# A change to a kernel

A Trainium2 kernel in raw Bass. Each change is traced through the code before it is run; then its result is given, and at the end why.

## The kernel

This version passes the check below. Parts that the changes do not touch are left out, as marked.

~~~python
from contextlib import ExitStack
import concourse.bass as bass
from concourse import mybir
F32 = mybir.dt.float32
BF16 = mybir.dt.bfloat16
ALU = mybir.AluOpType
ACT = mybir.ActivationFunctionType
AX = mybir.AxisListType
ET = mybir.EngineType
EPS = 1e-5
def perceiver_kernel(nc, x, ctx_in, Wq, bq, Wk, bk, Wv, bv, Wo, bo, g0, b0, g1, b1,
                     w_q, b_q, w_k, b_k, W1, fb1, W2, fb2, Wr, br, out):
    NB, SQ, D = x.shape
    SK = ctx_in.shape[1]
    H, DH = 16, D // 16
    P = 128
    KD = D // P
    NT = NB * SQ // P
    T = NB * SQ
    KT = -(-SK // P)
    KL = SK - (KT - 1) * P
    CH = 4
# ... lines 23 to 29 stand in the diff
    NKP = 2 * NC
    QR = 6 * DH
# ... lines 32 to 37 stand in the diff
    QD = w_q.shape[0]
    def width(c):
# ... lines 40 to 45 stand in the diff
            return ctx.enter_context(nc.sbuf_tensor(name, shape, dt))
        def sem(name):
            return ctx.enter_context(nc.semaphore(name))
        bank = [ctx.enter_context(nc.psum_tensor(f"bank{n}", [P, 512], F32)) for n in range(8)]
        bkT = [bank[0], bank[1]]
# ... lines 51 to 56 stand in the diff
        ident = sb("ident", [P, P])
        identb = sb("identb", [P, P], BF16)
        wq_sb = sb("wq_sb", [P, KD, D])
        wk_sb = sb("wk_sb", [P, KD, D])
        wv_sb = sb("wv_sb", [P, KD, D])
        wo_sb = sb("wo_sb", [P, KD, D])
        wkv = sb("wkv", [P, KD, D])
        bqc = sb("bqc", [P, KD])
        bqs = sb("bqs", [P, KD])
        bkc = sb("bkc", [P, KD])
        rows = sb("rows", [P, 7, D])
        bkv = sb("bkv", [P, D])
        x_sb = sb("x_sb", [P, NT, D])
        xn = sb("xn", [P, NT, D])
        xnT = sb("xnT", [P, KD, T])
        qtok = sb("qtok", [P, NT, D])
# ... lines 73 to 77 left out
        half = sb("half", [P, NT])
# ... lines 79 to 91 left out
        cx = ab("cx", [P, KT, D])
        cxT = ab("cxT", [P, KD, SK])
        kp = [ab(f"kp{n}", [P, KD, SK], BF16) for n in range(3)]
        res = ab("res", [P, RR, CH * P])
        kst = ab("kst", [KR, H, SK], BF16)
        qst = ab("qst", [QR, H, T], BF16)
        qb = ab("qb", [KR, H, SQ], BF16)
        vaug = ab("vaug", [P, KT, H, VW])
        osb = ab("osb", [P, H // 4 * P])
# ... lines 101 to 104 left out
        qf = setup_sb("qf", [P, KD, T])
        qp = [setup_sb(f"qp{n}", [P, KD, T], BF16) for n in range(3)]
        setup.close()
        prob = ab("prob", [P, RP, CH * P])
        mx = ab("mx", [P, H // 2, NC])
        nm = ab("nm", [P, NPJ])
        nr = ab("nr", [P, NPJ])
        mpt = ab("mpt", [P, NPJ, 4], BF16)
# ... lines 113 to 125 left out
        gT = sb("gT", [E_, T])
        acc = sb("acc", [P, NT, D])
        w1_sb = [sb(f"w1_sb{n}", [P, KD, F_]) for n in range(2)]
        w2_sb = [sb(f"w2_sb{n}", [P, FT, D]) for n in range(2)]
        hT = sb("hT", [P, FT, T])
# ... lines 131 to 136 stand in the diff
        s_var = sem("s_var")
        s_pow = sem("s_pow")
        s_half = sem("s_half")
        s_xn = sem("s_xn")
        s_xtr = sem("s_xtr")
# ... lines 142 to 146 left out
        s_bqs = sem("s_bqs")
        s_qps = sem("s_qps")
        s_qf = sem("s_qf")
        s_qtp = sem("s_qtp")
        s_qt = sem("s_qt")
        s_qparts = sem("s_qparts")
        l_qw = sem("l_qw")
# ... lines 154 to 160 stand in the diff
        s_k2 = sem("s_k2")
        s_k3 = sem("s_k3")
        l_kw = [sem(f"l_kw{g}") for g in range(2)]
        l_kst = [sem(f"l_kst{g}") for g in range(2)]
        s_qb = sem("s_qb")
        s_v = sem("s_v")
        s_vev = sem("s_vev")
        s_ms = sem("s_ms")
        s_mx = sem("s_mx")
        s_mp = sem("s_mp")
        s_mstep = sem("s_mstep")
        s_rec = sem("s_rec")
        s_mtr = sem("s_mtr")
        s_mrow = sem("s_mrow")
        s_st = sem("s_st")
        s_exp = sem("s_exp")
        s_pv = sem("s_pv")
        s_ocp = sem("s_ocp")
        s_otr = sem("s_otr")
        s_oev = sem("s_oev")
# ... lines 181 to 221 left out
        def link(dve, ins):
            chain[0] += 1
            ins.then_inc(s_chain, 1)
            dve.wait_ge(s_chain, chain[0])
        def layernorm(dve, dst, src, done=None):
            for t in range(NT):
                ins = dve.bn_stats(st[:, t, :], src[:, t, :])
            link(dve, ins)
            for t in range(NT):
                ins = dve.bn_aggr(mv[:, t, :], st[:, t, :])
# ... lines 232 to 240 left out
            for t in range(NT):
                ins = dve.tensor_scalar(dst[:, t, :], src[:, t, :], mv[:, t, 0:1], rstd[:, t:t + 1],
# ... lines 243 to 325 left out
        def tail_pe(pe):
# ... lines 327 to 336 left out
            for t in range(NT):
                for k in range(KD):
                    mm = pe.matmul(bank[2 + t // 2][:, (t % 2) * D:(t % 2 + 1) * D], xnT[:, k, t * P:(t + 1) * P],
                                   wo_sb[:, k, :], start=(k == 0 and t % 2 == 0), stop=(k == KD - 1),
                                   skip_group_check=True)
# ... lines 342 to 405 left out
        def tail_dve(dve):
# ... lines 407 to 431 left out
            for half in range(2):
                r = slice(half * SQ, (half + 1) * SQ)
                ins = dve.tensor_tensor(pblk[r, :, r], sc[r, :, :],
# ... lines 435 to 437 left out
            for n in range(2):
                dve.wait_ge(s_att, n + 1)
                ins = dve.tensor_tensor(x_sb[:, 2 * n:2 * n + 2, :], bank[2 + n][:, :].rearrange(
# ... lines 441 to 461 left out
            dve.tensor_tensor(gates[:, :, :], gates[:, :, :], r4[:, :].unsqueeze(2).broadcast_to(wide),
                              ALU.mult).then_inc(s_gate, 1)
            dve.wait_ge(s_b2, 1)
            for n in range(2):
                ins = dve.tensor_tensor(acc[:, 2 * n:2 * n + 2, :], bank[6 + n][:, :].rearrange(
                    "p (t d) -> p t d", t=2), x_sb[:, 2 * n:2 * n + 2, :], ALU.add)
            ins.then_inc(s_acc, 1)
            for e in range(E_):
                dve.wait_ge(s_y, FT * (e + 1))
                dve.wait_ge(s_acc, e + 1)
                for t in range(NT):
                    ins = dve.scalar_tensor_tensor(
                        out=acc[:, t, :], in0=bank[4 + 2 * (e % 2) + t // 2][:, (t % 2) * D:(t % 2 + 1) * D],
                        scalar=gates[:, t, e:e + 1], in1=acc[:, t, :], op0=ALU.mult, op1=ALU.add)
                ins.then_inc(s_acc, 1)
        block = ctx.enter_context(nc.Block())
        def proj_order():
            order = []
            for c in range(NC):
                order += [("t", c * KD + kt) for kt in range(KD)]
                if c:
                    order.append(("k", c - 1))
# ... lines 484 to 500 stand in the diff
                    order.append(("b", UG + w))
# ... lines 502 to 513 stand in the diff
            with nc.Fori(1, NB, engines=(eng_type,)) as i:
# ... lines 515 to 526 stand in the diff
            sp.dma_start(wqk[:, 0, :], w_q).then_inc(l_small, 16)
            sp.dma_start(wqk[:, 1, :], w_k).then_inc(l_small, 16)
            sp.dma_start(bqk[:, 0:1], b_q.rearrange("(p a) -> p a", a=1), allow_slow_non_contiguous=True).then_inc(l_small, 16)
            sp.dma_start(bqk[:, 1:2], b_k.rearrange("(p a) -> p a", a=1), allow_slow_non_contiguous=True).then_inc(l_small, 16)
            sp.dma_start(wr_sb[:, :, :], Wr.rearrange("(k p) e -> p k e", p=P)).then_inc(l_small, 16)
            sp.dma_start(br_row[:, :], br.rearrange("(a n) -> a n", a=1).broadcast_to([P, E_])).then_inc(l_small, 16)
            sp.dma_start(b1_rows[:, :], fb1.rearrange("e (f p) -> (e f) p", p=P)).then_inc(l_small, 16)
            sp.dma_start(b2_sb[:, :], fb2).then_inc(l_small, 16)
            sp.wait_ge(s_qparts, 3)
            for n in range(3):
                sp.dma_start(q_scr[n].rearrange("(k p) t -> p k t", p=P), qp[n][:, :, :]).then_inc(l_qw, 16)
            sp.wait_ge(l_qw, 48)
            for slot, part in enumerate((0, 1, 2, 0, 1, 0)):
                sp.dma_start(qst[slot * DH:(slot + 1) * DH, :, :],
                             q_scr[part].rearrange("(h d) t -> d h t", d=DH)).then_inc(l_qst, 16)
            def body(i, first):
                for g in range(2):
                    if g:
                        sp.wait_ge(s_k3, i * NKP + 2 * NC)
                    if not first:
                        sp.wait_ge(l_kst[g], i * 96)
                    if not g:
                        sp.wait_ge(s_k3, i * NKP + NC)
                    for n in range(3):
                        sp.dma_start(k_scr[n, g * P:(g + 1) * P, :], kp[n][:, g, :]).then_inc(l_kw[g], 16)
                for g in range(2):
                    if not first:
                        sp.wait_ge(s_pv, i * UB - (1 - g) * UG)
                    sp.wait_ge(l_kw[g], i * 48 + 48)
                    for slot, part in enumerate((0, 0, 0, 1, 1, 2)):
                        sp.dma_start(kst[slot * DH:(slot + 1) * DH, g * HG:(g + 1) * HG, :],
                                     k_scr[part, g * P:(g + 1) * P, :].rearrange("(h d) n -> d h n", d=DH)
                                     ).then_inc(l_kst[g], 16)
# ... lines 560 to 565 left out
        def _(pool):
# ... lines 567 to 579 left out
            pool.memset(osb[:, :], 0.0).then_inc(s_ones, 1)
            def body(i, first):
                if not first:
                    pool.wait_ge(s_qb, i)
                for k in range(NKP):
                    g, c = divmod(k, NC)
                    pool.wait_ge(s_k2, i * NKP + k + 1)
                    if not first and c == 0:
                        pool.wait_ge(l_kw[g], i * 48)
                    w = width(c)
                    pool.tensor_tensor(kp[2][:, g, c * CH * P:c * CH * P + w], res[:, k % RR, 0:w],
                                       kp[1][:, g, c * CH * P:c * CH * P + w], ALU.subtract).then_inc(s_k3, 1)
                if first:
                    pool.wait_ge(l_qst, 96)
                else:
                    pool.wait_ge(s_pv, i * UB)
                pool.wait_ge(s_k3, i * NKP + NKP)
                pool.tensor_copy(qb[0:QR, :, :], qst[:, :, bass.ds(i * SQ, SQ)]).then_inc(s_qb, 1)
# ... lines 598 to 600 left out
        def _(act):
            def load_ctx(b, c):
                full = min(CH, (SK - c * CH * P) // P)
                if full:
                    rows_ = ctx_in[bass.ds(b, 1), c * CH * P:(c * CH + full) * P, :]
                    act.dma_start(cx[:, c * CH:c * CH + full, :],
                                 rows_.rearrange("a (t p) d -> p (a t) d", p=P)).then_inc(l_ctx[c], 16)
                else:
                    act.dma_start(cx[0:KL, KT - 1:KT, :],
                                 ctx_in[bass.ds(b, 1), (KT - 1) * P:SK, :].rearrange("a p d -> p a d")
# ... lines 611 to 616 stand in the diff
            for n in range(2):
                act.wait_ge(s_wtr, n + 1)
                act.activation(wkT[:, n, :], bank[2 + n][:, 0:D], ACT.Copy).then_inc(s_wT, 1)
            act.wait_ge(s_bqs, 1)
            for m in range(KD):
                act.wait_ge(s_qps, m + 1)
                act.activation(qf[:, m, :], bank[4 + m][:, :], ACT.Identity, bias=bqs[:, m:m + 1],
                               scale=DH ** -0.5).then_inc(s_qf, 1)
# ... lines 625 to 670 stand in the diff
                body(i, False, batch_order(False), True)
            body(NB - 1, False, batch_order(False), False)
            body(NB, False, TAIL_ORDER, False)
            tail_act(act)
        @block.tensor
# ... lines 676 to 687 stand in the diff
                mm.then_inc(s_wtr, 1)
            pe.wait_ge(s_xT, 2)
            for m in range(KD):
                for k in range(KD):
                    mm = pe.matmul(bank[4 + m][:, :], wq_sb[:, k, m * P:(m + 1) * P], xnT[:, k, :],
# ... lines 693 to 695 left out
            for m in range(KD):
                for k in range(KD):
                    mm = pe.matmul(bank[6][:, m * D:(m + 1) * D], wkT[:, k, m * P:(m + 1) * P], wv_sb[:, k, :],
                                   start=(k == 0 and m == 0), stop=(k == KD - 1), skip_group_check=True)
            mm.then_inc(s_wkvp, 1)
            for t in range(NT):
                for k in range(KD):
                    mm = pe.matmul(bank[t // 2][:, (t % 2) * D:(t % 2 + 1) * D], xnT[:, k, t * P:(t + 1) * P],
                                   wq_sb[:, k, :], start=(k == 0 and t % 2 == 0), stop=(k == KD - 1),
                                   skip_group_check=True)
                if t % 2:
                    mm.then_inc(s_qtp, 1)
            for k in range(KD):
                mm = pe.matmul(bank[7][:, 0:D], bkc[:, k:k + 1].broadcast_to([P, P]), wv_sb[:, k, :],
                               start=(k == 0), stop=(k == KD - 1))
            mm.then_inc(s_qtp, 1)
# ... lines 712 to 835 stand in the diff
        @block.vector
# ... lines 837 to 893 stand in the diff
                            dve.wait_ge(s_mtr, 2 * i + n)
                        m0 = i * 8 + n * 4
                        dve.tensor_reduce(nm[:, :], mx[:, n * NPJ:(n + 1) * NPJ, :], AX.X, ALU.max, negate=True
                                          ).then_inc(s_mstep, 1)
                        dve.wait_ge(s_mstep, m0 + 1)
                        dve.tensor_copy(mpt[:, :, 0], nm[:, :]).then_inc(s_mstep, 1)
                        dve.wait_ge(s_mstep, m0 + 2)
                        dve.tensor_tensor(nr[:, :], nm[:, :], mpt[:, :, 0], ALU.subtract).then_inc(s_mstep, 1)
                        dve.wait_ge(s_mstep, m0 + 3)
                        dve.tensor_copy(mpt[:, :, 1], nr[:, :]).then_inc(s_mstep, 1)
                        dve.wait_ge(s_mstep, m0 + 4)
                        dve.tensor_tensor(mpt[:, :, 2], nr[:, :], mpt[:, :, 1], ALU.subtract).then_inc(s_mp, 1)
                    elif kind == "o" and not first:
                        dve.wait_ge(s_otr, i)
                        got = [bank[0][e * SQ:(e + 1) * SQ, :].rearrange("q (k j r) -> q k j r", k=H // 4, j=2)
                               for e in range(2)]
                        for e in range(2):
                            dve.reciprocal(rec[e * SQ:(e + 1) * SQ, :, :], got[e][:, :, :, e * VW + DH]
                                           ).then_inc(s_rec, 1)
                        dve.wait_ge(s_rec, 2 * i)
                        heads = oall[:, bass.ds(i - 1, 1), :].rearrange("q a (k j e d) -> q (a k) j e d", k=H // 4,
                                                                        j=2, e=2)
                        for e in range(2):
                            mul = dve.tensor_tensor(
                                heads[:, :, :, e, :], got[e][:, :, :, e * VW:e * VW + DH],
# ... lines 919 to 924 stand in the diff
            tail_dve(dve)
_INS = ["x", "ctx_1024", "L0_xattn_Wq", "L0_xattn_bq", "L0_xattn_Wk", "L0_xattn_bk", "L0_xattn_Wv", "L0_xattn_bv",
        "L0_xattn_Wo", "L0_xattn_bo", "L0_xattn_g0", "L0_xattn_b0", "L0_xattn_g1", "L0_xattn_b1",
        "L0_attn_w_q", "L0_attn_b_q", "L0_attn_w_k", "L0_attn_b_k",
        "L0_ffn_W1", "L0_ffn_b1", "L0_ffn_W2", "L0_ffn_b2", "L0_ffn_Wr", "L0_ffn_br"]
def kernel(**inputs):
# ... lines 931 to 936 left out
    for name in _INS:
        a = _np.ascontiguousarray(inputs[name])
        arrays[f"in_{name}"] = a
        args.append(nc.dram_tensor(f"in_{name}", a.shape, _mybir.dt.from_np(a.dtype), kind="ExternalInput").ap())
    shape = inputs["x"].shape
    args.append(nc.dram_tensor("out_0", shape, _mybir.dt.float32, kind="ExternalOutput").ap())
# ... lines 943 to 945 left out
~~~

## The check

Each version is built for the chip and then run in the instruction-level simulator with its race detector on. The run must end, and the outputs must be finite and agree with the reference within bounds. A version can fail by a data race, a semaphore race, a deadlock, NaN or inf, wrong values, a read of memory that it has not written, or a refusal by the build. The simulator fills memory that was never written with NaN and refuses most reads of bytes that still belong to an earlier tile.

## Change 1, to the kernel above

~~~diff
--- before.py
+++ after.py
@@ -23,7 +23,8 @@
     NC = -(-KT // CH)
     HG = H // 2
     NPJ = HG // 2
-    UG = NPJ * NC
+    FC = NC - 1
+    UG = NPJ * FC + 1
     UB = 2 * UG
     NV = -(-KT // 2)
     NTR = KD * NC
@@ -32,6 +33,7 @@
     KR = QR + 3
     VW = DH + 1
     RP = 4
+    assert KT == FC * CH + 1 and NPJ * P <= 512
     RR = 4
     E_, F_ = W1.shape[0], W1.shape[2]
     FT = F_ // P
@@ -40,6 +42,17 @@
         return min(CH * P, SK - c * CH * P)
     def keys(t):
         return min(P, SK - t * P)
+    def unit(u):
+        if u < UG - 1:
+            j, c = divmod(u, FC)
+            return [(j, c * CH + t, t) for t in range(CH)]
+        return [(j, KT - 1, j) for j in range(NPJ)]
+    def ring_free(n, b, first):
+        if n >= RP:
+            return b * UB + n - RP + 1
+        if first:
+            return None
+        return (b - 1) * UB + max(m for m in range(UB) if m % RP == n) + 1
     ctx = ExitStack()
     with ctx:
         def sb(name, shape, dt=F32):
@@ -51,6 +64,7 @@
         bkV = [bank[2], bank[1]]
         bkX = [bank[3], bank[4]]
         bkS = [bank[5], bank[6]]
+        bkK = [bank[5], bank[6], bank[3], bank[4]]
         bkO = bank[7]
         q_scr = nc.dram_tensor("q_parts", [3, D, T], BF16, kind="Internal").ap()
         k_scr = nc.dram_tensor("k_parts", [3, D, SK], BF16, kind="Internal").ap()
@@ -131,6 +145,7 @@
         s_const = sem("s_const")
         s_ones = sem("s_ones")
         l_x = sem("l_x")
+        l_wk = sem("l_wk")
         l_w = sem("l_w")
         l_rows = sem("l_rows")
         s_chain = sem("s_chain")
@@ -154,7 +169,7 @@
         l_qst = sem("l_qst")
         l_ctx = [sem(f"l_ctx{c}") for c in range(NC)]
         s_tr = sem("s_tr")
-        s_ctxT = sem("s_ctxT")
+        s_ctxT = [sem(f"s_ctxT{k}") for k in range(KD)]
         s_kproj = sem("s_kproj")
         s_k1 = sem("s_k1")
         s_res = sem("s_res")
@@ -484,17 +499,17 @@
             return order + [("k", NC - 1)] + [("k", NC + c) for c in range(NC)]
         def value_order():
             order, w = [("v", 0), ("o", 0)], 0
-            for v in range(1, NV):
-                order.append(("v", v))
-                while w < min(UG, (UG * v + NV - 3) // (NV - 2)):
+            for t in range(1, KT):
+                order.append(("v", t))
+                while w < min(UG, (UG * t + KT - 5) // (KT - 4)):
                     order.append(("b", w))
                     w += 1
-                if v == NV - 2:
+                if t == KT - 3:
                     order.append(("p", 0))
             return order + [("m", 0)]
         def score_order(g, beside):
             order, w = [], 0
-            for n in range(UG + 1):
+            for n in range(UG + 2):
                 if n < UG:
                     order.append(("s", g * UG + n))
                 while beside and w < min(UG, (4 * n + 6) // 3):
@@ -502,12 +517,11 @@
                     w += 1
                 if beside and n == UG - 2:
                     order.append(("p", 1))
-                if n:
-                    order.append(("a", g * UG + n - 1))
+                if n >= 2:
+                    order.append(("a", g * UG + n - 2))
             return order + ([("m", 1)] if beside else [])
         def batch_order(first):
-            return (proj_order() + ([] if first else score_order(1, False)) + value_order()
-                    + score_order(0, True))
+            return ([] if first else proj_order() + score_order(1, False)) + value_order() + score_order(0, True)
         TAIL_ORDER = score_order(1, False) + [("o", 0)]
         def over_batches(eng_type, body):
             body(0, True)
@@ -515,12 +529,13 @@
                 body(i, False)
         @block.sync
         def _(sp):
+            sp.dma_start(wk_sb[:, :, :], Wk.rearrange("(k p) n -> p k n", p=P)).then_inc(l_wk, 16)
+            sp.dma_start(bkc[:, :], bk.rearrange("(k p) -> p k", p=P), allow_slow_non_contiguous=True).then_inc(l_wk, 16)
             sp.dma_start(x_sb[:, :, :], x.rearrange("b s d -> (b s) d").rearrange("(t p) d -> p t d", p=P)
                          ).then_inc(l_x, 16)
-            for dst, src in ((wq_sb, Wq), (wk_sb, Wk), (wv_sb, Wv), (wo_sb, Wo)):
+            for dst, src in ((wq_sb, Wq), (wv_sb, Wv), (wo_sb, Wo)):
                 sp.dma_start(dst[:, :, :], src.rearrange("(k p) n -> p k n", p=P)).then_inc(l_w, 16)
             sp.dma_start(bqc[:, :], bq.rearrange("(k p) -> p k", p=P), allow_slow_non_contiguous=True).then_inc(l_w, 16)
-            sp.dma_start(bkc[:, :], bk.rearrange("(k p) -> p k", p=P), allow_slow_non_contiguous=True).then_inc(l_w, 16)
             for n, vec in enumerate((bq, bv, bo, g0, b0, g1, b1)):
                 sp.dma_start(rows[:, n, :], vec.rearrange("(a n) -> a n", a=1).broadcast_to([P, D])
                              ).then_inc(l_rows, 16)
@@ -611,6 +626,58 @@
                                  ).then_inc(l_ctx[c], 16)
             for c in range(NC):
                 load_ctx(0, c)
+            def body(i, first, order, more):
+                for kind, n in order:
+                    if kind == "t":
+                        c, kt = divmod(n, KD)
+                        act.wait_ge(s_tr, i * NTR + n + 1)
+                        if kt == 1:
+                            if more:
+                                load_ctx(i + 1, c)
+                            continue
+                        if n == 0 and not first:
+                            act.wait_ge(s_v, i * NV)
+                        w = width(c)
+                        act.activation(cxT[:, kt, c * CH * P:c * CH * P + w], bkT[n % 2][:, 0:w], ACT.Copy
+                                       ).then_inc(s_ctxT[kt], 1)
+                    elif kind == "k":
+                        g, c = divmod(n, NC)
+                        act.wait_ge(s_kproj, i * NKP + n + 1)
+                        if c == 0 and not first:
+                            act.wait_ge(l_kw[g], i * 48)
+                        w = width(c)
+                        act.activation(kp[0][:, g, c * CH * P:c * CH * P + w], bkK[n % 4][:, 0:w],
+                                       ACT.Identity, bias=bkc[:, g:g + 1]).then_inc(s_k1, 1)
+                    elif kind == "m":
+                        act.wait_ge(s_mtr, 2 * i + n + 1)
+                        act.activation(qb[QR:KR, n * HG:(n + 1) * HG, :],
+                                       bank[0][:, 0:HG * SQ // 2].bitcast(BF16)[0:3, :]
+                                       .rearrange("p (h q) -> p h q", q=SQ), ACT.Copy).then_inc(s_mrow, 1)
+                    elif kind == "s":
+                        b = i if n < UG else i - 1
+                        act.wait_ge(s_st, b * UB + n + 1)
+                        used = ring_free(n, b, first)
+                        if used is not None:
+                            act.wait_ge(s_pv, used)
+                        rows_ = P if n % UG < UG - 1 else KL
+                        act.activation(prob[0:rows_, n % RP, :], bkS[n % 2][0:rows_, :], ACT.Exp
+                                       ).then_inc(s_exp, 1)
+                    elif kind == "v" and (n % 2 or n == KT - 1):
+                        v = n // 2
+                        act.wait_ge(s_v, i * NV + v + 1)
+                        if v == 0 and not first:
+                            act.wait_ge(s_pv, i * UB)
+                        t, two, rows_ = 2 * v, n % 2 + 1, keys(n)
+                        act.activation(vaug[0:rows_, t:t + two, :, 0:DH],
+                                       bkV[v % 2][0:rows_, 0:two * D].rearrange("p (t h d) -> p t h d", t=two, d=DH),
+                                       ACT.Copy).then_inc(s_vev, 1)
+                    if kind == "a" and n == UB - 1:
+                        act.wait_ge(s_pv, i * UB)
+                        for half in range(2):
+                            r = 64 * half
+                            act.activation(osb[r:r + 2 * VW, :], bkO[r:r + 2 * VW, :], ACT.Copy
+                                           ).then_inc(s_ocp, 1)
+            body(0, True, proj_order(), True)
             for n in range(2):
                 act.wait_ge(s_xtr, n + 1)
                 act.activation(xnT[:, n, :], bank[n][:, :], ACT.Copy).then_inc(s_xT, 1)
@@ -625,46 +692,6 @@
             act.wait_ge(s_wkvp, 1)
             act.activation(wkv[:, :, :], bank[6][:, :].rearrange("p (k n) -> p k n", k=KD), ACT.Copy
                            ).then_inc(s_wkv, 1)
-            def body(i, first, order, more):
-                for kind, n in order:
-                    if kind == "t":
-                        c, kt = divmod(n, KD)
-                        act.wait_ge(s_tr, i * NTR + n + 1)
-                        if n == 0 and not first:
-                            act.wait_ge(s_v, i * NV)
-                        w = width(c)
-                        act.activation(cxT[:, kt, c * CH * P:c * CH * P + w], bkT[n % 2][:, 0:w], ACT.Copy
-                                       ).then_inc(s_ctxT, 1)
-                        if kt == KD - 1 and more:
-                            load_ctx(i + 1, c)
-                    elif kind == "k":
-                        g, c = divmod(n, NC)
-                        act.wait_ge(s_kproj, i * NKP + n + 1)
-                        if c == 0 and not first:
-                            act.wait_ge(l_kw[g], i * 48)
-                        w = width(c)
-                        act.activation(kp[0][:, g, c * CH * P:c * CH * P + w], bkX[n % 2][:, 0:w],
-                                       ACT.Identity, bias=bkc[:, g:g + 1]).then_inc(s_k1, 1)
-                    elif kind == "m":
-                        act.wait_ge(s_mtr, 2 * i + n + 1)
-                        act.activation(qb[QR:KR, n * HG:(n + 1) * HG, :],
-                                       bank[0][:, 0:HG * SQ // 2].bitcast(BF16)[0:3, :]
-                                       .rearrange("p (h q) -> p h q", q=SQ), ACT.Copy).then_inc(s_mrow, 1)
-                    elif kind == "s":
-                        b = i if n < UG else i - 1
-                        c = n % NC
-                        act.wait_ge(s_st, b * UB + n + 1)
-                        if not (first and n < RP):
-                            act.wait_ge(s_pv, b * UB + n - RP + 1)
-                        rows_, w = (P, CH * P) if c < NC - 1 or KL == P else (KL, P)
-                        act.activation(prob[0:rows_, n % RP, 0:w], bkS[n % 2][0:rows_, 0:w], ACT.Exp
-                                       ).then_inc(s_exp, 1)
-                    if kind == "s" and n == UB - 1:
-                        act.wait_ge(s_pv, i * UB)
-                        for half in range(2):
-                            r = 64 * half
-                            act.activation(osb[r:r + 2 * VW, :], bkO[r:r + 2 * VW, :], ACT.Copy
-                                           ).then_inc(s_ocp, 1)
             act.wait_ge(s_ones, 3)
             body(0, True, batch_order(True), True)
             with nc.Fori(1, NB - 1, engines=(ET.Activation,)) as i:
@@ -676,12 +703,142 @@
         def _(pe):
             pe.wait_ge(s_const, 4)
             pe.wait_ge(s_ones, 3)
+            def body(i, first, order):
+                for kind, n in order:
+                    if kind == "t":
+                        c, kt = divmod(n, KD)
+                        if kt == 0:
+                            pe.wait_ge(l_ctx[c], i * 16 + 16)
+                        if n >= 2:
+                            pe.wait_ge(s_ctxT[kt], i * NC + c)
+                        elif not first:
+                            if n == 0:
+                                pe.wait_ge(s_mrow, 2 * i)
+                            else:
+                                pe.wait_ge(s_vev, i * NV)
+                        for t in range(c * CH, min(KT, (c + 1) * CH)):
+                            mm = pe.transpose(bkT[n % 2][:, (t % CH) * P:(t % CH) * P + keys(t)],
+                                              cx[0:keys(t), t, kt * P:(kt + 1) * P],
+                                              ident[0:keys(t), 0:keys(t)])
+                        mm.then_inc(s_tr, 1)
+                    elif kind == "k":
+                        g, c = divmod(n, NC)
+                        if not g:
+                            for k in range(KD):
+                                pe.wait_ge(s_ctxT[k], i * NC + c + 1)
+                        if n >= 4:
+                            pe.wait_ge(s_res, i * NKP + n - 3)
+                        elif n == 2 and not first:
+                            pe.wait_ge(s_mx, i * UB)
+                        elif n == 0 and not first:
+                            pe.wait_ge(s_exp, i * UB - UG)
+                        w = width(c)
+                        for k in range(KD):
+                            mm = pe.matmul(bkK[n % 4][:, 0:w], wk_sb[:, k, g * P:(g + 1) * P],
+                                           cxT[:, k, c * CH * P:c * CH * P + w],
+                                           start=(k == 0), stop=(k == KD - 1))
+                        mm.then_inc(s_kproj, 1)
+                    elif kind == "v":
+                        v = n // 2
+                        if n % 2 == 0 and v >= 2:
+                            pe.wait_ge(s_vev, i * NV + v - 1)
+                        elif n == 0 and not first:
+                            pe.wait_ge(s_vev, i * NV)
+                        elif n == 2:
+                            pe.wait_ge(s_ctxT[1], i * NC + NC)
+                        for k in range(KD):
+                            mm = pe.matmul(bkV[v % 2][0:keys(n), (n % 2) * D:(n % 2 + 1) * D],
+                                           cxT[:, k, n * P:n * P + keys(n)], wkv[:, k, :],
+                                           start=(k == 0 and n % 2 == 0), stop=(k == KD - 1),
+                                           skip_group_check=True)
+                        if n % 2 or n == KT - 1:
+                            mm.then_inc(s_v, 1)
+                    elif kind == "b":
+                        g, u = divmod(n, UG)
+                        if u == 0:
+                            pe.wait_ge(l_kst[g], i * 96 + 96)
+                            pe.wait_ge(s_qb, i + 1)
+                        if n >= 2:
+                            pe.wait_ge(s_mx, i * UB + n - 1)
+                        else:
+                            pe.wait_ge(s_res, i * NKP + NKP - 1 + n)
+                        if u < UG - 1:
+                            j, c = divmod(u, FC)
+                            parts = [(j, c * CH * P, CH * P, 0)]
+                        else:
+                            parts = [(j, (KT - 1) * P, KL, j * KL) for j in range(NPJ)]
+                        for j, key, w, at in parts:
+                            for e in range(2):
+                                h = g * HG + 2 * j + e
+                                mm = pe.matmul(bkX[n % 2][64 * e:64 * e + SQ, at:at + w], qb[0:QR, h, :],
+                                               kst[0:QR, h, key:key + w], start=True, stop=True)
+                        mm.then_inc(s_ms, 1)
+                    elif kind == "m":
+                        pe.wait_ge(s_mp, 2 * i + n + 1)
+                        if n == 0:
+                            pe.wait_ge(s_ctxT[0], i * NC + NC)
+                            if not first:
+                                pe.wait_ge(s_oev, i)
+                        else:
+                            pe.wait_ge(s_mrow, 2 * i + 1)
+                        for j in range(NPJ):
+                            mm = pe.transpose(bank[0][:, 0:HG * SQ // 2].bitcast(BF16)[0:3, j * P:(j + 1) * P],
+                                              mpt[:, j, 0:3], identb[:, :])
+                        mm.then_inc(s_mtr, 1)
+                    elif kind == "s":
+                        b = i if n < UG else i - 1
+                        g, u = divmod(n, UG)
+                        if u == 0:
+                            pe.wait_ge(s_mrow, 2 * b + g + 1)
+                            pe.wait_ge(s_res, i * NKP + NKP - 2)
+                        if not (first and n < 2):
+                            pe.wait_ge(s_exp, b * UB + n - 1)
+                        for j, t, place in unit(u):
+                            for e in range(2):
+                                h = g * HG + 2 * j + e
+                                at = place * P + e * SQ
+                                mm = pe.matmul(bkS[n % 2][0:keys(t), at:at + SQ],
+                                               kst[0:KR, h, t * P:t * P + keys(t)], qb[0:KR, h, :],
+                                               start=True, stop=True)
+                        mm.then_inc(s_st, 1)
+                    elif kind == "a":
+                        b = i if n < UG else i - 1
+                        g, u = divmod(n, UG)
+                        if n == 0:
+                            pe.wait_ge(s_vev, i * NV + NV)
+                            if not first:
+                                pe.wait_ge(s_ocp, 2 * i)
+                        pe.wait_ge(s_exp, b * UB + n + 1)
+                        for j, t, place in unit(u):
+                            jj = g * NPJ + j
+                            r = 64 * (jj % 2)
+                            mm = pe.matmul(bkO[r:r + 2 * VW, (jj // 2) * P:(jj // 2 + 1) * P],
+                                           vaug[0:keys(t), t, 2 * jj:2 * jj + 2, :].rearrange("p h v -> p (h v)"),
+                                           prob[0:keys(t), n % RP, place * P:(place + 1) * P],
+                                           start=(t == 0 and jj < 2), stop=(t == KT - 1),
+                                           skip_group_check=True)
+                        mm.then_inc(s_pv, 1)
+                    elif kind == "o" and not first:
+                        pe.wait_ge(s_ocp, 2 * i)
+                        if order is not TAIL_ORDER:
+                            pe.wait_ge(s_ctxT[0], i * NC + NC)
+                        else:
+                            pe.wait_ge(s_mrow, 2 * i)
+                        for blk in range(H // 4):
+                            mm = pe.transpose(bank[0][:, blk * P:(blk + 1) * P], osb[:, blk * P:(blk + 1) * P],
+                                              ident[:, :])
+                        mm.then_inc(s_otr, 1)
+            pe.wait_ge(l_wk, 32)
+            body(0, True, proj_order())
+            for k in range(KD):
+                pe.wait_ge(s_ctxT[k], NC)
+            pe.wait_ge(s_res, NKP)
             pe.wait_ge(s_xn, NT)
             for k in range(KD):
                 for t in range(NT):
                     mm = pe.transpose(bank[k][:, t * P:(t + 1) * P], xn[:, t, k * P:(k + 1) * P], ident[:, :])
                 mm.then_inc(s_xtr, 1)
-            pe.wait_ge(l_w, 96)
+            pe.wait_ge(l_w, 64)
             for k in range(KD):
                 for t in range(KD):
                     mm = pe.transpose(bank[2 + k][:, t * P:(t + 1) * P], wk_sb[:, t, k * P:(k + 1) * P], ident[:, :])
@@ -712,124 +869,6 @@
             pe.wait_ge(s_wkv, 1)
             pe.wait_ge(s_qf, 2)
             pe.wait_ge(s_qt, 3)
-            def body(i, first, order):
-                for kind, n in order:
-                    if kind == "t":
-                        c, kt = divmod(n, KD)
-                        if kt == 0:
-                            pe.wait_ge(l_ctx[c], i * 16 + 16)
-                        if n >= 2:
-                            pe.wait_ge(s_ctxT, i * NTR + n - 1)
-                        elif not first:
-                            if n == 0:
-                                pe.wait_ge(s_mrow, 2 * i)
-                            else:
-                                pe.wait_ge(s_vev, i * NV)
-                        for t in range(c * CH, min(KT, (c + 1) * CH)):
-                            mm = pe.transpose(bkT[n % 2][:, (t % CH) * P:(t % CH) * P + keys(t)],
-                                              cx[0:keys(t), t, kt * P:(kt + 1) * P],
-                                              ident[0:keys(t), 0:keys(t)])
-                        mm.then_inc(s_tr, 1)
-                    elif kind == "k":
-                        g, c = divmod(n, NC)
-                        pe.wait_ge(s_ctxT, i * NTR + min(NTR, KD * (c + 1)))
-                        if n >= 2:
-                            pe.wait_ge(s_res, i * NKP + n - 1)
-                        elif not first:
-                            pe.wait_ge(s_mx, i * UB)
-                        w = width(c)
-                        for k in range(KD):
-                            mm = pe.matmul(bkX[n % 2][:, 0:w], wk_sb[:, k, g * P:(g + 1) * P],
-                                           cxT[:, k, c * CH * P:c * CH * P + w],
-                                           start=(k == 0), stop=(k == KD - 1))
-                        mm.then_inc(s_kproj, 1)
-                    elif kind == "v":
-                        if n >= 2:
-                            pe.wait_ge(s_vev, i * NV + n - 1)
-                        elif n == 0 and not first:
-                            pe.wait_ge(s_vev, i * NV)
-                        elif n == 1:
-                            pe.wait_ge(s_ctxT, i * NTR + NTR)
-                        tiles = range(2 * n, min(KT, 2 * n + 2))
-                        for t in tiles:
-                            for k in range(KD):
-                                mm = pe.matmul(bkV[n % 2][0:keys(t), (t % 2) * D:(t % 2 + 1) * D],
-                                               cxT[:, k, t * P:t * P + keys(t)], wkv[:, k, :],
-                                               start=(k == 0 and t % 2 == 0), stop=(k == KD - 1),
-                                               skip_group_check=True)
-                        mm.then_inc(s_v, 1)
-                    elif kind == "b":
-                        g, u = divmod(n, UG)
-                        j, c = divmod(u, NC)
-                        if u == 0:
-                            pe.wait_ge(l_kst[g], i * 96 + 96)
-                            pe.wait_ge(s_qb, i + 1)
-                        if n >= 2:
-                            pe.wait_ge(s_mx, i * UB + n - 1)
-                        else:
-                            pe.wait_ge(s_res, i * NKP + NKP - 1 + n)
-                        w = width(c)
-                        for e in range(2):
-                            h = g * HG + 2 * j + e
-                            mm = pe.matmul(bkX[n % 2][64 * e:64 * e + SQ, 0:w], qb[0:QR, h, :],
-                                           kst[0:QR, h, c * CH * P:c * CH * P + w], start=True, stop=True)
-                        mm.then_inc(s_ms, 1)
-                    elif kind == "m":
-                        pe.wait_ge(s_mp, 2 * i + n + 1)
-                        if n == 0:
-                            pe.wait_ge(s_ctxT, i * NTR + NTR)
-                            if not first:
-                                pe.wait_ge(s_oev, i)
-                        else:
-                            pe.wait_ge(s_mrow, 2 * i + 1)
-                        for j in range(NPJ):
-                            mm = pe.transpose(bank[0][:, 0:HG * SQ // 2].bitcast(BF16)[0:3, j * P:(j + 1) * P],
-                                              mpt[:, j, 0:3], identb[:, :])
-                        mm.then_inc(s_mtr, 1)
-                    elif kind == "s":
-                        b = i if n < UG else i - 1
-                        g, u = divmod(n, UG)
-                        j, c = divmod(u, NC)
-                        if u == 0:
-                            pe.wait_ge(s_mrow, 2 * b + g + 1)
-                        if not (first and n < 2):
-                            pe.wait_ge(s_exp, b * UB + n - 1)
-                        for t in range(c * CH, min(KT, (c + 1) * CH)):
-                            for e in range(2):
-                                h = g * HG + 2 * j + e
-                                at = (t % CH) * P + e * SQ
-                                mm = pe.matmul(bkS[n % 2][0:keys(t), at:at + SQ],
-                                               kst[0:KR, h, t * P:t * P + keys(t)], qb[0:KR, h, :],
-                                               start=True, stop=True)
-                        mm.then_inc(s_st, 1)
-                    elif kind == "a":
-                        b = i if n < UG else i - 1
-                        g, u = divmod(n, UG)
-                        j, c = divmod(u, NC)
-                        if n == 0:
-                            pe.wait_ge(s_vev, i * NV + NV)
-                            if not first:
-                                pe.wait_ge(s_ocp, 2 * i)
-                        pe.wait_ge(s_exp, b * UB + n + 1)
-                        jj = g * NPJ + j
-                        r = 64 * (jj % 2)
-                        for t in range(c * CH, min(KT, (c + 1) * CH)):
-                            mm = pe.matmul(bkO[r:r + 2 * VW, (jj // 2) * P:(jj // 2 + 1) * P],
-                                           vaug[0:keys(t), t, 2 * jj:2 * jj + 2, :].rearrange("p h v -> p (h v)"),
-                                           prob[0:keys(t), n % RP, (t % CH) * P:(t % CH + 1) * P],
-                                           start=(t == 0 and jj < 2), stop=(t == KT - 1),
-                                           skip_group_check=True)
-                        mm.then_inc(s_pv, 1)
-                    elif kind == "o" and not first:
-                        pe.wait_ge(s_ocp, 2 * i)
-                        if order is not TAIL_ORDER:
-                            pe.wait_ge(s_ctxT, i * NTR + NTR)
-                        else:
-                            pe.wait_ge(s_mrow, 2 * i)
-                        for blk in range(H // 4):
-                            mm = pe.transpose(bank[0][:, blk * P:(blk + 1) * P], osb[:, blk * P:(blk + 1) * P],
-                                              ident[:, :])
-                        mm.then_inc(s_otr, 1)
             over_batches(ET.PE, lambda i, first: body(i, first, batch_order(first)))
             body(NB, False, TAIL_ORDER)
             tail_pe(pe)
@@ -837,57 +876,40 @@
         def _(dve):
             dve.wait_ge(l_x, 16)
             layernorm(dve, xn, x_sb, s_xn)
-            dve.wait_ge(l_w, 96)
-            dve.tensor_scalar(bqs[:, :], bqc[:, :], DH ** -0.5, None, ALU.mult).then_inc(s_bqs, 1)
-            dve.wait_ge(s_qf, 2)
-            link(dve, dve.tensor_copy(qp[0][:, :, :], qf[:, :, :]))
-            link(dve, dve.tensor_tensor(qf[:, :, :], qf[:, :, :], qp[0][:, :, :], ALU.subtract))
-            link(dve, dve.tensor_copy(qp[1][:, :, :], qf[:, :, :]))
-            dve.tensor_tensor(qp[2][:, :, :], qf[:, :, :], qp[1][:, :, :], ALU.subtract).then_inc(s_qparts, 3)
-            dve.wait_ge(l_rows, 16 * 7)
-            dve.wait_ge(s_qtp, 3)
-            dve.tensor_tensor(bkv[:, :], bank[7][:, 0:D], rows[:, 1, :], ALU.add).then_inc(s_qt, 1)
-            for n in range(2):
-                ins = dve.tensor_tensor(qtok[:, 2 * n:2 * n + 2, :],
-                                        bank[n][:, :].rearrange("p (t d) -> p t d", t=2),
-                                        rows[:, 0:1, :].broadcast_to([P, 2, D]), ALU.add)
-                ins.then_inc(s_qt, 1)
-            dve.wait_ge(s_qt, 3)
-            link(dve, dve.tensor_tensor(qtok[:, :, :], qtok[:, :, :],
-                                        bkv[:, :].unsqueeze(1).broadcast_to([P, NT, D]), ALU.add))
             def body(i, first, order):
                 for kind, n in order:
-                    if kind == "k":
+                    if kind == "t" and n % KD == 1:
+                        c = n // KD
+                        dve.wait_ge(s_tr, i * NTR + n + 1)
+                        if n == 1 and not first:
+                            dve.wait_ge(s_v, i * NV)
+                        w = width(c)
+                        dve.tensor_copy(cxT[:, 1, c * CH * P:c * CH * P + w], bkT[1][:, 0:w]).then_inc(s_ctxT[1], 1)
+                    elif kind == "k":
                         g, c = divmod(n, NC)
                         w = width(c)
                         at = slice(c * CH * P, c * CH * P + w)
                         dve.wait_ge(s_k1, i * NKP + n + 1)
                         if not (first and n < RR):
                             dve.wait_ge(s_k3, i * NKP + n - RR + 1)
-                        dve.scalar_tensor_tensor(out=res[:, n % RR, 0:w], in0=bkX[n % 2][:, 0:w],
+                        dve.scalar_tensor_tensor(out=res[:, n % RR, 0:w], in0=bkK[n % 4][:, 0:w],
                                                  scalar=bkc[:, g:g + 1], in1=kp[0][:, g, at],
                                                  op0=ALU.add, op1=ALU.subtract).then_inc(s_res, 1)
                         dve.wait_ge(s_res, i * NKP + n + 1)
                         if c == 0 and not first:
                             dve.wait_ge(l_kw[g], i * 48)
                         dve.tensor_copy(kp[1][:, g, at], res[:, n % RR, 0:w]).then_inc(s_k2, 1)
-                    elif kind == "v":
-                        dve.wait_ge(s_v, i * NV + n + 1)
-                        if n == 0 and not first:
-                            dve.wait_ge(s_pv, i * UB)
-                        t = 2 * n
-                        if t + 1 < KT:
-                            two, rows_ = 2, P
+                    elif kind == "b":
+                        g, u = divmod(n, UG)
+                        dve.wait_ge(s_ms, i * UB + n + 1)
+                        if u < UG - 1:
+                            j, c = divmod(u, FC)
+                            dve.tensor_reduce(mx[:, g * NPJ + j, c:c + 1], bkX[n % 2][:, :], AX.X, ALU.max
+                                              ).then_inc(s_mx, 1)
                         else:
-                            two, rows_ = 1, keys(t)
-                        dve.tensor_copy(vaug[0:rows_, t:t + two, :, 0:DH],
-                                        bkV[n % 2][0:rows_, 0:two * D].rearrange(
-                                            "p (t h d) -> p t h d", t=two, d=DH)).then_inc(s_vev, 1)
-                    elif kind == "b":
-                        j, c = divmod(n, NC)
-                        dve.wait_ge(s_ms, i * UB + n + 1)
-                        dve.tensor_reduce(mx[:, j, c:c + 1], bkX[n % 2][:, 0:width(c)], AX.X, ALU.max
-                                          ).then_inc(s_mx, 1)
+                            dve.tensor_reduce(mx[:, g * NPJ:(g + 1) * NPJ, FC],
+                                              bkX[n % 2][:, 0:NPJ * KL].rearrange("p (j k) -> p j k", j=NPJ),
+                                              AX.X, ALU.max).then_inc(s_mx, 1)
                     elif kind == "p":
                         dve.wait_ge(s_mx, i * UB + (n + 1) * UG)
                         if n or not first:
@@ -919,6 +941,26 @@
                                 rec[e * SQ:(e + 1) * SQ, :, :].unsqueeze(3).broadcast_to([SQ, H // 4, 2, DH]),
                                 ALU.mult)
                         mul.then_inc(s_oev, 1)
+            dve.wait_ge(l_wk, 32)
+            body(0, True, proj_order())
+            dve.wait_ge(l_w, 64)
+            dve.tensor_scalar(bqs[:, :], bqc[:, :], DH ** -0.5, None, ALU.mult).then_inc(s_bqs, 1)
+            dve.wait_ge(s_qf, 2)
+            link(dve, dve.tensor_copy(qp[0][:, :, :], qf[:, :, :]))
+            link(dve, dve.tensor_tensor(qf[:, :, :], qf[:, :, :], qp[0][:, :, :], ALU.subtract))
+            link(dve, dve.tensor_copy(qp[1][:, :, :], qf[:, :, :]))
+            dve.tensor_tensor(qp[2][:, :, :], qf[:, :, :], qp[1][:, :, :], ALU.subtract).then_inc(s_qparts, 3)
+            dve.wait_ge(l_rows, 16 * 7)
+            dve.wait_ge(s_qtp, 3)
+            dve.tensor_tensor(bkv[:, :], bank[7][:, 0:D], rows[:, 1, :], ALU.add).then_inc(s_qt, 1)
+            for n in range(2):
+                ins = dve.tensor_tensor(qtok[:, 2 * n:2 * n + 2, :],
+                                        bank[n][:, :].rearrange("p (t d) -> p t d", t=2),
+                                        rows[:, 0:1, :].broadcast_to([P, 2, D]), ALU.add)
+                ins.then_inc(s_qt, 1)
+            dve.wait_ge(s_qt, 3)
+            link(dve, dve.tensor_tensor(qtok[:, :, :], qtok[:, :, :],
+                                        bkv[:, :].unsqueeze(1).broadcast_to([P, NT, D]), ALU.add))
             dve.wait_ge(s_ones, 3)
             over_batches(ET.DVE, lambda i, first: body(i, first, batch_order(first)))
             body(NB, False, TAIL_ORDER)
~~~

### Trace

1. Hunks in order.
 - Constants: `FC = NC - 1`, `UG = NPJ * FC + 1`, a new assert, `unit(u)`, `ring_free`, and `bkK = [bank[5], bank[6], bank[3], bank[4]]`.
 - Semaphores: `l_wk` is new and `s_ctxT` becomes one per kt.
 - Orders: values go tile by tile, "a" lags "s" by two, and the first projection leaves `batch_order(True)`.
 - SP: Wk and bk load first, on `l_wk`.
 - Act: the body moves up, runs `proj_order()` before setup, evacuates values, and copies `osb` at "a".
 - PE: the body moves up, and k uses `bkK`. "b", "s" and "a" use merged last units, and "s" gets an `s_res` wait.
 - DVE: copies kt 1 of `cxT`, and reduces a merged last unit.

2. Sizes. `2 * SQ = P` follows from the score layout, so SQ = 64. Two W halves give D = 256, KD = 2, H = 16, NPJ = 4. SK is not printed. The assert admits KT = 5, 9, 13 and so on. `load_ctx` loads only whole tiles or a lone ragged one, which fits a last chunk of one tile. The name `ctx_1024` together with a ragged tail suggests SK a little above 1024, so KT = 9, NC = 3, FC = 2, NKP = 6, UG = 9, UB = 18, NV = 5. The spreading over `KT - 4` also makes little sense for KT = 5. This size is an inference; other sizes are weighed below.

3. Loads. `l_w` now counts wq, wv, wo and bqc: 4 × 16 = 64, matching both `wait_ge(l_w, 64)`. `l_wk` counts 32. Act reads `bkc` with no `l_wk` wait of its own, but waits `s_kproj`, which PE raises only after `pe.wait_ge(l_wk, 32)`. Ordered.

4. Transposes. The order is t0 t1 t2 t3 k0 t4 t5 k1 k2 k3 k4 k5. t2 rewrites bank 0 after `s_ctxT[0] >= i*3+1`, Act's first copy. t3 rewrites bank 1 after `s_ctxT[1] >= i*3+1`, DVE's. k0 waits for both at 1. Act reloads `cx` chunk c after `s_tr` for kt 1, when both transposes of that chunk have finished. Closed by `act.wait_ge(s_tr, i * NTR + n + 1)`.

5. Does the early first projection deadlock? DVE's k4 needs Pool's `s_k3 >= 1`. Pool's first body starts with `pool.wait_ge(s_k2, ...)`, and its qst wait comes after the loop. SP waits `s_qparts` meanwhile, but nothing in the first projection waits for SP after the loads. Setup then begins behind `pe.wait_ge(s_res, NKP)` and `s_ctxT[k] >= NC`, so banks 0 to 6 are free for it. Pool lines 567 to 579 are left out.

6. Values. `s_v` rises at n = 1, 3, 5, 7, 8: five, equal to NV. Bank 1 is first rewritten at n = 2, behind `s_ctxT[1] >= i*3+3`. n = 4 waits `s_vev >= i*5+1`, the release of bank 2. Act's v = 0 waits `s_pv >= i*18`, so `vaug` has no reader left. These hold.

7. Merged units. Scores of the last unit go to columns `place*128 + e*64`, filling 512 columns on KL rows. Exp covers exactly `[0:KL, :]`, and "a" reads `place*P:(place+1)*P`. `mx` gets columns 0, 1 for each j and column 2 from the reduce over `NPJ*KL`. In bank 7, jj = 0 and 1 start at t = 0 and clear the bits; later jj find clear bits and overwrite, and the last unit accumulates. The Trainium skill's zero-region rule supports this, since jj 0 covers partitions 0–33 (two quadrants) and jj 1 covers 64–97.

8. The `prob` ring. For n = 4 the wait is `b*18+1`, unit 0 consumed. For n = 0 of the next batch the latest m with m % 4 == 0 is 16, giving 17; n = 1 gives 18, n = 2 gives 15, n = 3 gives 16. All right. With lag two, s4 comes after a1 in PE order, and Act's fifth exp needs only a0. No cycle.

9. Projection banks. With `bkK[n % 4]`, k0..k5 use banks 5, 6, 3, 4, 5, 6. k0 waits `s_exp >= i*18-9`, so group 0's score readers have finished. k2 waits `s_mx >= i*18`. k4 waits `s_res >= i*6+1` and k5 waits `i*6+2`, each releasing the previous holder. Good on entry.

10. Now the exit from banks 5 and 6. In batch 1, PE runs k4 (bank 5), k5 (bank 6), then s9, with n = 9, b = 0, u = 0. s9 writes `bkS[9 % 2]`, bank 6. Its waits are `s_mrow >= 2b+g+1` = 2, `s_res >= i*NKP + NKP - 2` = 6 + 4 = 10, and `s_exp >= b*UB+n-1` = 8. `s_res` = 10 means k0..k3 of batch 1 have been read by DVE. k5 is released only at 12.

11. Does something else order it? `s_mrow` = 2 and `s_exp` = 8 were reached in batch 0, so neither says anything about k5. The first "a" comes after s11 and waits for an exp. Nothing else on PE lies between k5 and s9. Act's k5 read of bank 6 (`kp[0]`) and DVE's k5 `scalar_tensor_tensor` of bank 6 are therefore unordered with the s9 matmuls. s10 on bank 5 has the same lack against k4, whose release is 11.

12. The removed code kept k on `bkX`, so scores never shared its banks. Group 0's s0 is protected by b1, which waits `s_res >= i*6+6`; only group 1, straight after the projection, is exposed. The bound NKP - 2 is right only if the last two k's use banks 3 and 4, that is, when NKP is a multiple of 4: KT = 5 or 13. With NKP = 6 it is two short.

13. Remaining places. Outside `TAIL_ORDER`, "o" and the first "m" on bank 0 wait `s_ctxT[0] >= i*3+3`, the copy of t4. `osb` is copied after `s_pv >= i*18`, before `s_ocp` reaches PE. No further fault.

14. Weighing: for KT = 9 the score matmul of batch 1 writes bank 6 while Act and DVE may still read the projection, and no semaphore orders them. The Trainium skill's PSUM page names a PE write against another engine's read of one bank and quadrant as a collision. Overwritten projection values would also be wrong, but the race should be met first. The doubt is the unseen SK: with NKP a multiple of 4 the traced lines would hold. The forecast is a data race.

Verdict before the run: it fails with a data race (chance of passing: 27 in 100).

### Result

The version deadlocked.

~~~text
DeadlockException: Deadlock detected!
simulate(): machine quiescent with 20 timeline(s) still parked — deadlock:
  core 0 I-157: parked on SemWait { wait: SyncWait { sync_type: semaphore, id: 156, ant_name: Some("s_oev"), wait_mode: sem_ge_imm, wait_value: Some(8), wait_reg: None }, receive_overhead_ns: 0 }
  core 0 I-2249: parked on SemWait { wait: SyncWait { sync_type: semaphore, id: 134, ant_name: Some("s_res"), wait_mode: sem_ge_imm, wait_value: Some(70), wait_reg: None }, receive_overhead_ns: 12 }
  core 0 I-297: parked on SemWait { wait: SyncWait { sync_type: semaphore, id: 107, ant_name: Some("s_var"), wait_mode: sem_ge_imm, wait_value: Some(2), wait_reg: None }, receive_overhead_ns: 35 }
  core 0 I-3456: parked on SemWait { wait: SyncWait { sync_type: semaphore, id: 155, ant_name: Some("s_otr"), wait_mode: sem_ge_imm, wait_value: Some(8), wait_reg: None }, receive_overhead_ns: 7 }
[cut]
~~~

## Trying a fix

The cut message shows a wait for `s_res` >= 70 and two waits for 8, on `s_otr` and `s_oev`. `pe.wait_ge(s_res, i * NKP + NKP - 2)`, added by the change, gives 70 at i = 8, NKP = 8, so NB = 8, NC = 4 and KT = 13, not step 2's 9. `TAIL_ORDER` runs this wait at i = NB but holds no "k": DVE raises `s_res` only 8 * 8 = 64 times. PE parks at s13, so the last scores, `s_otr` and, in turn, `s_oev` never come. At this size the bound is right in the earlier batches: k4 and k5, the last users of banks 5 and 6, are released at six. The tail has no projection to await, so the repair drops the wait there only.

~~~diff
--- before.py
+++ after.py
@@ -791,5 +791,6 @@
                         if u == 0:
                             pe.wait_ge(s_mrow, 2 * b + g + 1)
-                            pe.wait_ge(s_res, i * NKP + NKP - 2)
+                            if order is not TAIL_ORDER:
+                                pe.wait_ge(s_res, i * NKP + NKP - 2)
                         if not (first and n < 2):
                             pe.wait_ge(s_exp, b * UB + n - 1)
~~~

The tail's s13 then waits only for `s_mrow` >= 16 and `s_exp` >= 7 * 26 + 12 = 194, both reachable, and no projection of batch 8 writes banks 5 or 6. Batches 1 to 7 keep their wait. With UB = 26 the ring counts 25, 26, 23 and 24 and the tail's `s_pv` and `s_ocp` counts agree. The remaining risk is a race or wrong values hidden by the deadlock, or a left-out tail line. Chance of passing: 88 in 100.

The patched version passed the check.

The run confirms that the score wait in the tail was the only fault the check met; the patched version was not run on a chip. The guard cures it: the wait is dropped only where no projection runs, and the counts that the tail's s13 still waits for are reachable. It takes back no other part of the change. In the printed lines no other tail wait counts "k" or "t" work of batch NB; for the tail lines left out only the passing run speaks.

## Why change 1 failed

The rule is code arithmetic: a wait for at least a count ends only if the orders together raise that count. Before the change, projections used `bkX` and scores `bkS`, which share no bank, so the scores needed no `s_res` wait and the tail had none to meet. In the tail `s_exp` still guards the two score banks. A chip would hang too (not run): the Trainium skill's page on debugging hangs lists unsatisfiable semaphore waits as a usual cause.

The trace in hindsight. Step 10 went wrong. It quoted `pe.wait_ge(s_res, i * NKP + NKP - 2)` and ran it only for batch 1, where the value 10 of its size is reached, assuming that every call that enters "s" after batch 0 has projected in the same i. `TAIL_ORDER = score_order(1, False) + [("o", 0)]` and `body(NB, False, TAIL_ORDER)` show that the tail has not. With any NKP above 2 the bound exceeds the total, so SK was not needed.

Step 2 inferred KT = 9 from an input name and a ragged tail, and was wrong. The unit orders and counts that steps 4, 6 to 9 and 13 give for that size are not those of the run, where NC = 4, NV = 7 and UB = 26. At the true size k6 and k7 use banks 3 and 4, so the race of steps 10 to 12 and 14 does not exist there. The patched version keeps that bank map and the wait inside the batches, and passed. Step 12 had named KT = 13 as safe from that race.

Step 14's remark that with NKP a multiple of 4 the traced lines would hold is false, since the quoted wait hangs the tail at NKP = 8. Step 13's "No further fault" never evaluated that wait in the tail.

To carry over. When a wait is added to a body that runs for several orders, evaluate its value for each call, the tail's included, and compare it with the increments that can be made without passing that wait.
